# A change to a kernel

A Trainium2 kernel in Tile. Each change is traced through the code before it is run; then its result is given, and at the end why.

## The inputs

From the reference program:

~~~python
kernel_name = 'mk_conv_seq_d2_conv_nchw128_22acc5'
~~~

The reference program's inputs, by name, type and shape:

~~~text
x: float32 [4, 128, 128, 128]
L0_conv_mlp_w1: float32 [256, 128]
L0_conv_mlp_b1: float32 [256]
L0_conv_mlp_w2: float32 [128, 256]
L0_conv_mlp_b2: float32 [128]
L0_conv_in_proj_w: float32 [512, 128]
L0_conv_conv_w: float32 [256, 1, 4]
L0_conv_conv_b: float32 [256]
L0_conv_x_proj_w: float32 [40, 256]
L0_conv_dt_proj_w: float32 [256, 8]
L0_conv_dt_proj_b: float32 [256]
L0_conv_A_log: float32 [256, 16]
L0_conv_D: float32 [256]
L0_conv_out_proj_w: float32 [128, 256]
L0_conv_gn_w: float32 [128]
L0_conv_gn_b: float32 [128]
L1_conv_gn_gamma: float32 [256]
L1_conv_gn_beta: float32 [256]
L1_conv_agg_w: float32 [128, 256]
L1_conv_agg_b: float32 [128]
L1_conv_wg_w: float32 [4, 128]
L1_conv_wg_b: float32 [4]
L1_conv_filt_w: float32 [4, 128, 128, 65, 2]
L1_conv_residual_weight: float32 []
~~~

## The kernel

This version passes the check below.

~~~python
from collections import defaultdict
from contextlib import ExitStack
from functools import partial
from types import SimpleNamespace
import concourse.bass as bass
import concourse.tile as tile
from concourse import mybir
from concourse._compat import with_exitstack
F32 = mybir.dt.float32
AF = mybir.ActivationFunctionType
ALU = mybir.AluOpType
AX = mybir.AxisListType
PSUM = bass.MemoryType.PSUM
DRAM = bass.MemoryType.DRAM
P = 128
T = 512
DG = 32
SQ = 4
NP = 16
CC = 8
EPS = 1e-5
@with_exitstack
def kernel_body(ctx: ExitStack, tc: tile.TileContext, a: dict, out: bass.AP):
    nc = tc.nc
    x = a["x"]
    B, C, H, W = x.shape
    L = H * W
    NCH = L // T
    DI = a["mlp_w1T"].shape[1]
    NH = DI // P
    NS = (a["x_wT"].shape[1] - a["dt_wT"].shape[0]) // 2
    NG = NS // SQ
    ND = P // DG
    R = a["dt_wT"].shape[0]
    NX = R + 2 * NS
    KC = a["conv_wT"].shape[0]
    HALO = KC - 1
    WF = W // 2 + 1
    NF = a["wg_wT"].shape[1]
    cpool = ctx.enter_context(tc.tile_pool(name="const", bufs=1))
    dpool = ctx.enter_context(tc.tile_pool(name="dram", bufs=1, space=DRAM))
    loads = [0]
    def const(name, shape, src):
        t = cpool.tile(shape, F32, tag=name, name=name)
        eng = (nc.sync, nc.scalar)[loads[0] % 2]
        loads[0] += 1
        eng.dma_start(out=t, in_=src)
        return t
    def col(name):
        n = a[name].shape[0] // P
        return const(name, [P, n], a[name].rearrange("(j p) -> p j", p=P))
    w1 = const("w1", [P, DI], a["mlp_w1T"])
    b1 = col("mlp_b1")
    w2 = const("w2", [P, NH, C], a["mlp_w2T"].rearrange("(j p) c -> p j c", p=P))
    b2 = col("mlp_b2")
    win = const("win", [P, 2 * DI], a["in_wT"])
    cb = col("conv_b")
    wx = const("wx", [P, NH, NX], a["x_wT"].rearrange("(j p) r -> p j r", p=P))
    wdt = const("wdt", [R, DI], a["dt_wT"])
    bdt = col("dt_b")
    alog = const("alog", [P, NH * NG * ND], a["alog_q"])
    sel = const("sel", [P, DG], a["c_sel"])
    dvec = col("D")
    wo = const("wo", [P, NH, C], a["out_wT"].rearrange("(j p) c -> p j c", p=P))
    gnw = col("gn_w")
    gnb = col("gn_b")
    ident = const("ident", [P, P], a["c_ident"])
    g0 = const("g0", [P, P], a["c_g0"])
    g1 = const("g1", [P, P], a["c_g1"])
    gam = col("gn_gamma")
    bet = col("gn_beta")
    wagg = const("wagg", [P, 2, C], a["agg_wT"].rearrange("(j p) o -> p j o", p=P))
    bagg = col("agg_b")
    wwg = const("wwg", [P, NF], a["wg_wT"])
    bwg = const("bwg", [P, NF], a["wg_b"].partition_broadcast(P))
    resw = const("resw", [P, 1], a["residual_weight"].partition_broadcast(P))
    eps = cpool.tile([P, 1], F32, tag="eps", name="eps")
    nc.vector.memset(eps, EPS)
    ones = cpool.tile([P, P], F32, tag="ones", name="ones")
    nc.vector.memset(ones, 1.0)
    amat = cpool.tile([P, NH * NG * ND], F32, tag="amat", name="amat")
    nc.scalar.activation(amat, alog, AF.Exp)
    nc.vector.tensor_scalar_mul(amat, amat, -1.0)
    diag = cpool.tile([P, NH, P], F32, tag="diag", name="diag")
    for j in range(NH):
        nc.vector.tensor_scalar_mul(diag[:, j, :], ident, dvec[:, j : j + 1])
    wck = cpool.tile([P, KC, DI], F32, tag="wck", name="wck")
    with tc.tile_pool(name="taps", bufs=1) as taps:
        cwb = taps.tile([P, KC, DI], F32, tag="cwb", name="cwb")
        nc.sync.dma_start(out=cwb, in_=a["conv_wT"].partition_broadcast(P))
        for t in range(KC):
            nc.vector.tensor_mul(wck[:, t, :], win[:, 0:DI], cwb[:, t, :])
    weff0 = cpool.tile([P, C], F32, tag="weff0", name="weff0")
    nc.vector.tensor_scalar_mul(weff0, wagg[:, 0, :], gam[:, 0:1])
    nc.vector.scalar_tensor_tensor(weff0, wagg[:, 1, :], gam[:, 1:2], weff0, ALU.mult, ALU.add)
    bias0 = cpool.tile([P, 1], F32, tag="bias0", name="bias0")
    wts = [cpool.tile([P, NF], F32, tag=f"wts{b}", name=f"wts{b}") for b in range(B)]
    x1 = [dpool.tile([C, H, W], F32, tag=f"x1_{b}", name=f"x1_{b}") for b in range(B)]
    x1flat = [t.rearrange("c h w -> c (h w)") for t in x1]
    xflat = x.rearrange("b c h w -> b c (h w)")
    shared = SimpleNamespace(**{k: v for k, v in locals().items() if k not in ("ctx", "tc")})
    block0(tc, shared)
    block1(tc, shared)
def block0(tc, s):
    nc, B, NCH, NH, NS, NG, ND, R, NX, KC, HALO, C, L, NF, DI = (
        s.nc, s.B, s.NCH, s.NH, s.NS, s.NG, s.ND, s.R, s.NX, s.KC, s.HALO, s.C, s.L, s.NF, s.DI,
    )
    NT = T // P
    with ExitStack() as ctx:
        def pool(name, bufs, **kw):
            return ctx.enter_context(tc.tile_pool(name=name, bufs=bufs, **kw))
        p1 = pool("p1", 1)
        p2 = pool("p2", 2)
        hpool = pool("hb", 4)
        tiny = pool("tiny", 2)
        dbc = pool("dbc", 2, space=DRAM)
        dob = pool("dob", 2, space=DRAM)
        psp = pool("psp", 2, space=PSUM)
        psy = pool("psy", 1, space=PSUM)
        pst = pool("pst", 1, space=PSUM)
        psd = pool("psd", 2, space=PSUM)
        def psum(n):
            return psp.tile([P, T], F32, tag="pp", name=f"pp_{n}")
        pb0 = psum("bias0")
        for j in range(2):
            nc.tensor.matmul(pb0[:, 0:1], s.wagg[:, j, :], s.bet[:, j : j + 1], start=j == 0, stop=j == 1)
        nc.vector.tensor_add(s.bias0, pb0[:, 0:1], s.bagg)
        st = {}
        stats = {}
        outs = {}
        def replicated(ap):
            return ap.rearrange("d (o t) -> o d t", o=1).to_broadcast([SQ, DG, T])
        def pre(k):
            b, i = divmod(k, NCH)
            d = st[k] = {}
            ps = {}
            def load():
                xt = d["xt"] = p1.tile([P, T], F32, tag="xt", name=f"xt_{k}")
                nc.sync.dma_start(out=xt, in_=s.xflat[b, :, i * T : (i + 1) * T])
            def h1_mm():
                for j in range(NH):
                    ps["h", j] = psum(f"h1_{k}_{j}")
                    nc.tensor.matmul(ps["h", j], s.w1[:, j * P : (j + 1) * P], d["xt"], start=True, stop=True)
            def h1_act():
                d["h1"] = p1.tile([P, NH, T], F32, tag="h1", name=f"h1_{k}")
                for j in range(NH):
                    nc.scalar.activation(d["h1"][:, j, :], ps["h", j], AF.Relu, bias=s.b1[:, j : j + 1])
            def xm_mm():
                ps["xm"] = psum(f"xm_{k}")
                for j in range(NH):
                    nc.tensor.matmul(ps["xm"], s.w2[:, j, :], d["h1"][:, j, :], start=j == 0, stop=j == NH - 1)
            def xm_act():
                xm = d["xm"] = p2.tile([P, HALO + T], F32, tag="xm", name=f"xm_{k}")
                if i == 0:
                    nc.vector.memset(xm[:, 0:HALO], 0.0)
                else:
                    nc.scalar.copy(xm[:, 0:HALO], st[k - 1]["xm"][:, T : T + HALO])
                nc.scalar.activation(xm[:, HALO:], ps["xm"], AF.Identity, bias=s.b2)
            def z_mm():
                for j in range(NH):
                    ps["z", j] = psum(f"z_{k}_{j}")
                    w = s.win[:, DI + j * P : DI + (j + 1) * P]
                    nc.tensor.matmul(ps["z", j], w, d["xm"][:, HALO:], start=True, stop=True)
            def z_act():
                d["zs"] = p2.tile([P, NH, T], F32, tag="zs", name=f"zs_{k}", bufs=3)
                for j in range(NH):
                    nc.scalar.copy(d["zs"][:, j, :], ps["z", j])
            def cv_mm(j):
                ps["cv", j] = psum(f"cv_{k}_{j}")
                for t in range(KC):
                    w = s.wck[:, t, j * P : (j + 1) * P]
                    nc.tensor.matmul(ps["cv", j], w, d["xm"][:, t : t + T], start=t == 0, stop=t == KC - 1)
            def silu_act():
                u = d["u"] = p2.tile([P, NH, T], F32, tag="u", name=f"u_{k}")
                for j in range(NH):
                    nc.scalar.activation(u[:, j, :], ps["cv", j], AF.Silu, bias=s.cb[:, j : j + 1])
                nc.scalar.activation(d["zs"], d["zs"], AF.Silu)
            def xd_mm():
                ps["xd"] = psum(f"xd_{k}")
                for j in range(NH):
                    nc.tensor.matmul(
                        ps["xd"][0:NX, :], s.wx[:, j, :], d["u"][:, j, :], start=j == 0, stop=j == NH - 1
                    )
            def xd_act():
                xd = d["xd"] = p2.tile([NX, T], F32, tag="xd", name=f"xd_{k}")
                nc.scalar.copy(xd, ps["xd"][0:NX, :])
                bc = d["bc"] = dbc.tile([2, NS, T], F32, tag="bc", name=f"bc_{k}")
                nc.sync.dma_start(out=bc.rearrange("q s t -> (q s) t"), in_=xd[R:NX, :])
            def bc_load():
                for q, tag in enumerate("BC"):
                    t = d[tag] = p2.tile([P, NG - 1 + q, T], F32, tag=f"r{tag}", name=f"r{tag}_{k}")
                    for g in range(1 - q, NG):
                        rows = d["bc"][q, g * SQ : (g + 1) * SQ, :].rearrange("s (o t) -> s o t", o=1)
                        nc.sync.dma_start(out=t[:, g - 1 + q, :], in_=rows.to_broadcast([SQ, DG, T]))
            def dt_mm():
                for j in range(NH):
                    ps["dt", j] = psum(f"dt_{k}_{j}")
                    nc.tensor.matmul(
                        ps["dt", j], s.wdt[:, j * P : (j + 1) * P], d["xd"][0:R, :], start=True, stop=True
                    )
            def dt_act():
                delta = d["dn"] = p1.tile([P, NH, T], F32, tag="delta", name=f"delta_{k}")
                d["dd"] = dbc.tile([2, DI, T], F32, tag="dd", name=f"dd_{k}")
                for j in range(NH):
                    nc.scalar.activation(delta[:, j, :], ps["dt", j], AF.Softplus, bias=s.bdt[:, j : j + 1])
                for j in range(NH):
                    nc.sync.dma_start(out=d["dd"][0, j * P : (j + 1) * P, :], in_=delta[:, j, :])
            def xd_turn():
                ps["xt"] = turned(f"xdt_{k}")
                for t in range(NT):
                    nc.tensor.transpose(ps["xt"][:, t, 0:NX], d["xd"][:, t * P : (t + 1) * P], s.ident[0:NX, 0:NX])
            def xd_turn_act():
                d["xdt"] = p1.tile([P, NT, NX], F32, tag="xdt", name=f"xdt_{k}")
                nc.scalar.copy(d["xdt"], ps["xt"][:, :, 0:NX])
            def du_turn(h):
                ps["dut"] = turned(f"dut_{k}_{h}")
                for t in range(2):
                    for j in range(NH):
                        at = (2 * h + t) * P
                        nc.tensor.transpose(
                            ps["dut"][:, 2 * t + j, :], d["dn"][:, j, at : at + P], s.ident
                        )
            def bt_act(h, n0, n1):
                if h == n0 == 0:
                    d["bt"] = p2.tile([P, NT, NH * ND, SQ, DG], F32, tag="bt", name=f"bt_{k}")
                for n in range(n0, n1):
                    t, q = divmod(n, SQ)
                    src = ps["dut"][:, 2 * t : 2 * t + 2, :].rearrange("p j (g d) -> p (j g) d", d=DG)
                    nc.scalar.activation(
                        d["bt"][:, 2 * h + t, :, q, :], src, AF.Copy, scale=d["xdt"][:, 2 * h + t, R + q : R + q + 1]
                    )
            def du_pool(j):
                du = d["dn"][:, j, :]
                nc.gpsimd.tensor_tensor(du, du, d["u"][:, j, :], ALU.mult)
                nc.sync.dma_start(out=d["dd"][1, j * P : (j + 1) * P, :], in_=du)
            def rep_load(j):
                for q, tag in enumerate(("delta", "du")):
                    t = d[tag, j] = p2.tile([P, ND, T], F32, tag=f"r{tag}", name=f"r{tag}_{k}_{j}")
                    for g in range(ND):
                        r = j * P + g * DG
                        nc.sync.dma_start(out=t[:, g, :], in_=replicated(d["dd"][q, r : r + DG, :]))
            return [
                (-9, "pe", load), (-7, "pe", h1_mm), (-6, "act", h1_act), (-5, "pe", xm_mm), (-4, "act", xm_act),
                (-3, "pe", z_mm), (-2, "act", z_act), (-1, "pe", partial(cv_mm, 0)), (0, "pe", partial(cv_mm, 1)),
                (2, "act", silu_act), (3, "pe", xd_mm), (4, "act", xd_act), (5, "pe", dt_mm), (5, "act", bc_load),
                (6, "act", dt_act), (7, "pool", partial(du_pool, 0)), (8, "pool", partial(du_pool, 1)),
                (9, "act", partial(rep_load, 0)), (16, "pe", partial(rep_load, 1)),
                (5, "pe", xd_turn), (5, "act", xd_turn_act), (9, "pe", partial(du_turn, 0)),
                (9, "act", partial(bt_act, 0, 0, 2)), (10, "act", partial(bt_act, 0, 2, 4)),
                (11, "act", partial(bt_act, 0, 4, 8)), (12, "pe", partial(du_turn, 1)),
                (12, "act", partial(bt_act, 1, 0, 2)), (13, "act", partial(bt_act, 1, 2, 6)),
                (14, "act", partial(bt_act, 1, 6, 8)),
            ]
        def turned(n):
            return pst.tile([P, NT, P], F32, tag="pt", name=f"pt_{n}")
        def place(r, p):
            return (p - r) % ND
        def dbu(u):
            k, r = divmod(u, NH * NG)
            j, r = divmod(r, NG)
            d = st[k]
            hb = d["hb", j, r] = hpool.tile([P, ND, T], F32, tag="hb", name=f"hb_{k}_{j}_{r}")
            p = 1
            while p < NG:
                m = place(r, p)
                n = min(NG - p, ND - m)
                nc.gpsimd.tensor_tensor(
                    hb[:, p : p + n, :], d["du", j][:, m : m + n, :], d["B"][:, p - 1 : p - 1 + n, :], ALU.mult
                )
                p += n
        def pair(n):
            k, r = divmod(n, NP)
            u, p = divmod(r, ND // 2)
            j, r = divmod(u, NG)
            return k, j, r, 2 * p
        def dbu_turn(n):
            k, j, r, p = pair(n)
            d = st[k]
            ps = d["ps", j, r, p] = psd.tile([P, 2, T], F32, tag="da", name=f"ps_{k}_{j}_{r}_{p}")
            if p == 0:
                for t in range(NT):
                    src = d["bt"][:, t, j * ND + place(r, 0), :, :].rearrange("p s d -> p (s d)")
                    nc.tensor.transpose(ps[:, 0, t * P : (t + 1) * P], src, s.ident)
        def exps(n):
            k, j, r, p = pair(n)
            d = st[k]
            for q in range(2):
                m = place(r, p + q)
                if p + q:
                    da = d["ps", j, r, p][:, q, :]
                else:
                    da = d["da0"] = p2.tile([P, T], F32, tag="da", name=f"da_{k}_{j}_{r}")
                c = (j * NG + p + q) * ND + m
                nc.scalar.activation(da, d["delta", j][:, m, :], AF.Exp, scale=s.amat[:, c : c + 1])
        def scans(n):
            k, j, r, p = pair(n)
            d = st[k]
            hb = d["hb", j, r][:, p : p + 2, :]
            ps = d.pop(("ps", j, r, p))
            dve = p > 0 and not (k % 2 and j == 1 and r == 2)
            last = d["last", j, r, p] = tiny.tile([P, 2], F32, tag=f"st{j}_{r}_{p}", name=f"st_{k}_{j}_{r}_{p}")
            h = ps if dve else p2.tile([P, 2, T], F32, tag="h", name=f"h_{k}_{j}_{r}_{p}")
            for q in range(2):
                da, b = (ps, hb[:, q, :]) if p + q else (d.pop("da0"), ps[:, q, :])
                da = da[:, q, :] if p + q else da
                init = 0.0 if k % NCH == 0 else st[k - 1]["last", j, r, p][:, q : q + 1]
                nc.vector.tensor_tensor_scan(h[:, q, :], da, b, init, ALU.mult, ALU.add)
            eng = nc.vector if dve else nc.gpsimd
            eng.tensor_tensor(hb, h, d["C"][:, p : p + 2, :], ALU.mult)
            nc.scalar.copy(last, h[:, :, T - 1])
        def sums(u):
            k, r = divmod(u, NH * NG)
            j, r = divmod(r, NG)
            d = st[k]
            if r == 0:
                y = d["y", j] = psy.tile([P, T], F32, tag="y", name=f"y_{k}_{j}")
                nc.tensor.matmul(y, s.diag[:, j, :], d["u"][:, j, :], start=True, stop=False)
            y = d["y", j]
            for p in range(ND):
                m = place(r, p)
                nc.tensor.matmul(
                    y[m * DG : (m + 1) * DG, :], s.sel, d["hb", j, r][:, p, :], start=False, stop=r == NG - 1
                )
        def post(k):
            b, i = divmod(k, NCH)
            d = st[k]
            def gate(j):
                nc.vector.tensor_mul(d["zs"][:, j, :], d["zs"][:, j, :], d["y", j])
            def o_mm():
                d["po"] = psum(f"o_{k}")
                for j in range(NH):
                    nc.tensor.matmul(d["po"], s.wo[:, j, :], d["zs"][:, j, :], start=j == 0, stop=j == NH - 1)
            def o_act():
                if i == 0:
                    stats[b] = tiny.tile([P, NCH, 6], F32, tag="stats", name=f"stats_{b}")
                    outs[b] = dob.tile([C, L], F32, tag="ob", name=f"ob_{b}")
                d["o"] = p2.tile([P, T], F32, tag="o", name=f"o_{k}", bufs=3)
                nc.scalar.copy(d["o"], d["po"])
                nc.sync.dma_start(out=outs[b][:, i * T : (i + 1) * T], in_=d["o"])
            def o_stats():
                nc.vector.bn_stats(stats[b][:, i, :], d["o"])
                st.pop(k - 1, None)
            return [
                (26, "gate", partial(gate, 0)), (34, "gate", partial(gate, 1)), (35, "pe", o_mm), (36, "act", o_act),
                (50, "dve", o_stats),
            ]
        def group_norm(b, mat, which, stat, at, then):
            g = {}
            def small(n, m=1):
                g[n] = tiny.tile([P, m], F32, tag=n, name=f"{n}_{which}_{b}")
                return g[n]
            def aggregate():
                nc.vector.bn_aggr(small("mv", 2), stat().rearrange("p n q -> p (n q)"))
            def mean_mm():
                ps = g["ps"] = psum(f"gm_{which}_{b}")
                nc.tensor.matmul(ps[:, 0:1], mat, g["mv"][:, 0:1], start=True, stop=True)
            def spread_act():
                mv = g["mv"]
                nc.scalar.copy(small("mean"), g["ps"][:, 0:1])
                q = small("q")
                nc.scalar.activation(q, mv[:, 0:1], AF.Square, scale=-1.0, bias=g["mean"])
                nc.scalar.activation(q, q, AF.Identity, bias=mv[:, 1:2])
            def var_mm():
                ps = g["ps"] = psum(f"gv_{which}_{b}")
                nc.tensor.matmul(ps[:, 0:1], mat, g["q"], start=True, stop=True)
            def root_act():
                nc.scalar.activation(small("rstd"), g["ps"][:, 0:1], AF.Sqrt, bias=s.eps)
            def invert():
                nc.vector.reciprocal(g["rstd"], g["rstd"])
                then(g["mean"], g["rstd"])
            return [
                (at, "dve", aggregate), (at, "end", mean_mm), (at + 1, "act", spread_act), (at + 3, "pe", var_mm),
                (at + 3, "act", root_act), (at + 3, "dve", invert),
            ]
        def finish(b):
            g = {}
            def start(mean, rstd):
                for n in ("scale", "bias"):
                    g[n] = tiny.tile([P, 1], F32, tag=n, name=f"{n}_{b}")
                nc.scalar.activation(g["scale"], s.gnw, AF.Identity, scale=rstd)
                nc.scalar.activation(g["bias"], mean, AF.Identity, scale=g["scale"])
                nc.scalar.activation(g["bias"], g["bias"], AF.Identity, scale=-1.0, bias=s.gnb)
                g["stat"] = tiny.tile([P, NCH, 6], F32, tag="stats1", name=f"stats1_{b}")
            def norm_load(i):
                xr = g["x", i] = p2.tile([P, T], F32, tag="xr", name=f"xr_{b}_{i}")
                o = g["o", i] = p2.tile([P, T], F32, tag="o", name=f"of_{b}_{i}", bufs=3)
                nc.sync.dma_start(out=xr, in_=s.xflat[b, :, i * T : (i + 1) * T])
                nc.sync.dma_start(out=o, in_=outs[b][:, i * T : (i + 1) * T])
            def norm_act(i):
                nc.scalar.activation(g["o", i], g["o", i], AF.Silu, bias=g["bias"], scale=g["scale"])
            def norm_mm(i):
                g["px", i] = psum(f"xr_{b}_{i}")
                nc.tensor.matmul(g["px", i], s.ident, g.pop(("x", i)), start=True, stop=True)
            def norm_dve(i):
                o = g.pop(("o", i))
                nc.vector.tensor_add(o, o, g.pop(("px", i)))
                nc.vector.bn_stats(g["stat"][:, i, :], o)
                nc.sync.dma_start(out=s.x1flat[b][:, i * T : (i + 1) * T], in_=o)
            def middle(mean, rstd):
                g["mean"] = mean
                g["weff"] = tiny.tile([P, C], F32, tag="weff", name=f"weff_{b}")
                nc.scalar.activation(g["weff"], s.weff0, AF.Identity, scale=rstd)
                g["acc"] = tiny.tile([P, NCH], F32, tag="acc", name=f"acc_{b}")
            def bias_mm():
                g["ps"] = psum(f"bv_{b}")
                nc.tensor.matmul(g["ps"][:, 0:1], g["weff"], g["mean"], start=True, stop=True)
            def bias_act():
                g["bv"] = tiny.tile([P, 1], F32, tag="bv", name=f"bv_{b}")
                nc.scalar.activation(g["bv"], g["ps"][:, 0:1], AF.Identity, scale=-1.0, bias=s.bias0)
            def agg_load(i):
                x1 = g["x1", i] = p2.tile([P, T], F32, tag="xr", name=f"x1_{b}_{i}")
                nc.sync.dma_start(out=x1, in_=s.x1flat[b][:, i * T : (i + 1) * T])
            def agg_mm(i):
                ps = g["pa", i] = psum(f"agg_{b}_{i}")
                nc.tensor.matmul(ps, g["weff"], g.pop(("x1", i)), start=True, stop=True)
            def agg_act(i):
                ps = g.pop(("pa", i))
                nc.scalar.activation(ps, ps, AF.Relu, bias=g["bv"], accum_out=g["acc"][:, i : i + 1])
            def pool_dve():
                g["pooled"] = tiny.tile([P, 1], F32, tag="pooled", name=f"pooled_{b}")
                nc.vector.reduce_sum(g["pooled"], g["acc"], axis=AX.X)
            def pool_act():
                g["pbc"] = tiny.tile([P, P], F32, tag="pbc", name=f"pbc_{b}")
                nc.scalar.activation(g["pbc"], s.ones, AF.Identity, scale=g["pooled"])
            def logits_mm():
                g["ps"] = psum(f"lg_{b}")
                nc.tensor.matmul(g["ps"][:, 0:NF], g["pbc"], s.wwg, start=True, stop=True)
            def logits_dve():
                lg = g["lg"] = tiny.tile([P, NF], F32, tag="lg", name=f"lg_{b}")
                mx = g["mx"] = tiny.tile([P, 1], F32, tag="mx", name=f"mx_{b}")
                nc.vector.scalar_tensor_tensor(lg, g["ps"][:, 0:NF], 1.0 / L, s.bwg, ALU.mult, ALU.add)
                nc.vector.reduce_max(mx, lg, axis=AX.X)
            def softmax_act():
                mx, lg = g["mx"], g["lg"]
                nc.scalar.mul(mx, mx, -1.0)
                total = g["total"] = tiny.tile([P, 1], F32, tag="total", name=f"total_{b}")
                nc.scalar.activation(lg, lg, AF.Exp, bias=mx, accum_out=total)
            def softmax_dve():
                nc.vector.reciprocal(g["total"], g["total"])
            def weights_act():
                nc.scalar.activation(s.wts[b], g["lg"], AF.Identity, scale=g["total"])
            todo = group_norm(b, s.g0, 0, lambda: stats[b], NP + 7, start)
            for i in range(NCH):
                c = (2 + i // 2) * NP
                r = i % 2
                todo += [
                    (c - 3 + r, "pe", partial(norm_load, i)), (c + 2, "act", partial(norm_act, i)),
                    (c + 7, "pe", partial(norm_mm, i)), (c + 8, "gate", partial(norm_dve, i)),
                ]
            c += NP
            todo += group_norm(b, s.g1, 1, lambda: g["stat"], c - 8, middle)
            todo += [(c - 4, "pe", bias_mm), (c - 4, "act", bias_act)]
            for i in range(NCH):
                todo += [
                    (c + 4, "dve", partial(agg_load, i)), (c + 7, "pe", partial(agg_mm, i)),
                    (c + 8, "act", partial(agg_act, i)),
                ]
                c += NP * (i % 2)
            return todo + [
                (c, "dve", pool_dve), (c + 1, "act", pool_act), (c + 4, "pe", logits_mm), (c + 4, "dve", logits_dve),
                (c + 5, "act", softmax_act), (c + 6, "dve", softmax_dve), (c + 7, "act", weights_act),
            ]
        n_chunks = B * NCH
        todo = defaultdict(list)
        for k in range(n_chunks):
            for at, phase, f in pre(k) + post(k):
                todo[at + (k - 1) * NP, phase].append(f)
        for b in range(B):
            for at, phase, f in finish(b):
                todo[at + (b + 1) * NCH * NP, phase].append(f)
        for n in range(n_chunks * NP):
            todo[n - 1, "exps"].append(partial(exps, n))
            todo[n - 1, "turn"].append(partial(dbu_turn, n))
            todo[n, "scans"].append(partial(scans, n))
            if n % 2 == 0:
                todo[n - 2, "dbu"].append(partial(dbu, n // 2))
            else:
                todo[n + 2, "sums"].append(partial(sums, n // 2))
        slots = [n for n, _ in todo]
        with tc.manual_schedule():
            for n in range(min(slots), max(slots) + 1):
                for phase in ("sums", "turn", "pe", "exps", "act", "pool", "dbu", "gate", "scans", "dve", "end"):
                    for f in todo[n, phase]:
                        f()
def block1(tc, s):
    nc, B, C, H, W, WF, NF = s.nc, s.B, s.C, s.H, s.W, s.WF, s.NF
    filt = s.a["filt_w"].rearrange("f c h w q -> h f c (w q)")
    with ExitStack() as ctx:
        def pool(name, bufs, **kw):
            return ctx.enter_context(tc.tile_pool(name=name, bufs=bufs, **kw))
        p1 = pool("fc", 1)
        p2 = pool("f2", 2)
        p3 = pool("f3", 3)
        psa = pool("psa", 2, space=PSUM)
        psx = pool("psx", 2, space=PSUM)
        psz = pool("psz", 2, space=PSUM)
        pso = pool("pso", 2, space=PSUM)
        def const(name, shape):
            t = p1.tile(shape, F32, tag=name, name=name)
            nc.sync.dma_start(out=t, in_=s.a[name])
            return t
        fh = const("c_fh", [H, 2 * H])
        fwr = const("c_fwr", [W, 2 * WF])
        fwi = const("c_fwi", [W, 2 * WF])
        ihc = const("c_ihc", [H, H])
        ihs = const("c_ihs", [H, H])
        iw = const("c_iw", [W, W])
        def load(c0):
            ft = p2.tile([H, NF, CC, 2 * WF], F32, tag="ft", name=f"ft_{c0}")
            for f in range(NF):
                nc.sync.dma_start(out=ft[:, f], in_=filt[:, f, c0 : c0 + CC, :])
            return ft
        def load_x(c0, b):
            xt = p3.tile([H, CC, W], F32, tag="xt1", name=f"xt1_{c0}_{b}", bufs=4)
            nc.sync.dma_start(out=xt, in_=s.x1[b][c0 : c0 + CC].rearrange("c h w -> h c w"))
            return xt
        def forward(c0, b, ft, xt):
            n = f"{c0}_{b}"
            wb = p2.tile([H, CC, 2 * WF], F32, tag="wb", name=f"wb_{n}")
            nc.vector.tensor_scalar_mul(wb, ft[:, 0], s.wts[b][0:H, 0:1])
            for f in range(1, NF):
                nc.vector.scalar_tensor_tensor(wb, ft[:, f], s.wts[b][0:H, f : f + 1], wb, ALU.mult, ALU.add)
            xs = p2.tile([H, CC, 2, WF], F32, tag="xs", name=f"xs_{n}")
            for m in range(0, CC, 2):
                pa = psa.tile([W, 2, 2 * H], F32, tag="pa", name=f"pa_{n}_{m}")
                for q in range(2):
                    nc.tensor.matmul(pa[:, q, :], xt[:, m + q, :], fh, start=True, stop=True)
                sa = p3.tile([W, 2, 2 * H], F32, tag="sa", name=f"sa_{n}_{m}")
                nc.scalar.copy(sa, pa)
                px = psx.tile([H, 2, 2 * WF], F32, tag="px", name=f"px_{n}_{m}")
                for q in range(2):
                    nc.tensor.matmul(px[:, q, :], sa[:, q, 0:H], fwr, start=True, stop=False)
                    nc.tensor.matmul(px[:, q, :], sa[:, q, H:], fwi, start=False, stop=True)
                nc.scalar.copy(xs[:, m : m + 2].rearrange("h c q k -> h c (q k)"), px)
            return wb, xs
        def multiply(c0, b, wb, xs):
            n = f"{c0}_{b}"
            def t(tag, k=WF):
                return p2.tile([H, CC, k], F32, tag=tag, name=f"{tag}_{n}")
            wv = wb.rearrange("h c (k q) -> h c k q", q=2)
            wre, wim = wv[:, :, :, 0], wv[:, :, :, 1]
            sq = p2.tile([H, CC, 2, WF], F32, tag="sq", name=f"sq_{n}")
            nc.scalar.activation(sq, xs, AF.Square)
            re, im = t("re"), t("im")
            nc.gpsimd.tensor_tensor(re, sq[:, :, 0, :], sq[:, :, 1, :], ALU.subtract)
            nc.vector.scalar_tensor_tensor(im, xs[:, :, 0, :], 2.0, xs[:, :, 1, :], ALU.mult, ALU.mult)
            rr, ii, ri, ir = t("rr"), t("ii"), t("ri"), t("ir")
            nc.gpsimd.tensor_tensor(rr, re, wre, ALU.mult)
            nc.vector.tensor_tensor(ii, im, wim, ALU.mult)
            nc.gpsimd.tensor_tensor(ri, re, wim, ALU.mult)
            nc.vector.tensor_tensor(ir, im, wre, ALU.mult)
            y1, y2 = t("y1", W), t("y2", W)
            nc.vector.tensor_tensor(y1[:, :, 0:WF], rr, ii, ALU.subtract)
            nc.gpsimd.tensor_tensor(y1[:, :, WF:], ri[:, :, 1 : WF - 1], ir[:, :, 1 : WF - 1], ALU.add)
            nc.vector.tensor_tensor(y2[:, :, 0:WF], ri, ir, ALU.add)
            nc.gpsimd.tensor_tensor(y2[:, :, WF:], ii[:, :, 1 : WF - 1], rr[:, :, 1 : WF - 1], ALU.subtract)
            return y1, y2
        def inverse(c0, b, xt, y1, y2):
            n = f"{c0}_{b}"
            ot = p2.tile([H, CC, W], F32, tag="ot", name=f"ot_{n}")
            for m in range(0, CC, 4):
                pz = psz.tile([W, 4, H], F32, tag="pz", name=f"pz_{n}_{m}")
                for q in range(4):
                    nc.tensor.matmul(pz[:, q, :], y1[:, m + q, :], ihc, start=True, stop=False)
                    nc.tensor.matmul(pz[:, q, :], y2[:, m + q, :], ihs, start=False, stop=True)
                sz = p3.tile([W, 4, H], F32, tag="sz", name=f"sz_{n}_{m}")
                nc.scalar.copy(sz, pz)
                po = pso.tile([H, 4, W], F32, tag="po", name=f"po_{n}_{m}")
                for q in range(4):
                    nc.tensor.matmul(po[:, q, :], sz[:, q, :], iw, start=True, stop=True)
                nc.vector.scalar_tensor_tensor(
                    ot[:, m : m + 4], xt[:, m : m + 4], s.resw[0:H], po, ALU.mult, ALU.add
                )
            nc.sync.dma_start(out=s.out[b, c0 : c0 + CC].rearrange("c h w -> h c w"), in_=ot)
        units = [(c0, b) for c0 in range(0, C, CC) for b in range(B)]
        fts = {0: load(0)}
        xts = {units[0]: load_x(*units[0])}
        spectra = {}
        for n in range(len(units) + 1):
            if n + 1 < len(units):
                c0, b = units[n + 1]
                if c0 not in fts:
                    fts[c0] = load(c0)
                xts[c0, b] = load_x(c0, b)
            if n < len(units):
                c0, b = units[n]
                spectra[c0, b] = forward(c0, b, fts[c0], xts[c0, b])
            if n:
                u = units[n - 1]
                y1, y2 = multiply(*u, *spectra.pop(u))
                inverse(*u, xts.pop(u), y1, y2)
def _layout(inputs):
    import numpy as np
    v = {k: np.asarray(x) for k, x in inputs.items()}
    p0 = {k[len("L0_conv_"):]: x for k, x in v.items() if k.startswith("L0_conv_")}
    p1 = {k[len("L1_conv_"):]: x for k, x in v.items() if k.startswith("L1_conv_")}
    _, C, H, W = v["x"].shape
    out = {
        "x": v["x"],
        "mlp_w1T": p0["mlp_w1"].T,
        "mlp_w2T": p0["mlp_w2"].T,
        "in_wT": p0["in_proj_w"].T,
        "conv_wT": p0["conv_w"][:, 0, :].T,
        "alog_q": p0["A_log"].reshape(2, 4, 32, 4, 4).transpose(4, 2, 0, 3, 1).reshape(128, 32),
        "x_wT": p0["x_proj_w"].T,
        "dt_wT": p0["dt_proj_w"].T,
        "dt_b": p0["dt_proj_b"],
        "out_wT": p0["out_proj_w"].T,
        "agg_wT": p1["agg_w"].T,
        "wg_wT": p1["wg_w"].T,
        "residual_weight": p1["residual_weight"].reshape(1),
    }
    for k in ("mlp_b1", "mlp_b2", "conv_b", "D", "gn_w", "gn_b"):
        out[k] = p0[k]
    for k in ("gn_gamma", "gn_beta", "agg_b", "wg_b", "filt_w"):
        out[k] = p1[k]
    def groups(n):
        g = np.arange(C) // (C // n)
        return (g[:, None] == g[None, :]) * (n / C)
    def angle(n, rows, cols):
        return 2 * np.pi * ((np.asarray(rows)[:, None] * np.asarray(cols)[None, :]) % n) / n
    h, w, k = np.arange(H), np.arange(W), np.arange(W // 2 + 1)
    ah, aw, ai = angle(H, h, h), angle(W, w, k), angle(W, k, w)
    twice = np.where((k == 0) | (k == W // 2), 1.0, 2.0)[:, None]
    consts = {
        "c_ident": np.eye(C),
        "c_sel": np.tile(np.eye(32), (4, 1)),
        "c_g0": groups(4),
        "c_g1": groups(16),
        "c_fh": np.concatenate([np.cos(ah), -np.sin(ah)], 1) / np.sqrt(H),
        "c_fwr": np.concatenate([np.cos(aw), -np.sin(aw)], 1) / np.sqrt(W),
        "c_fwi": np.concatenate([np.sin(aw), np.cos(aw)], 1) / np.sqrt(W),
        "c_ihc": np.cos(ah) / np.sqrt(H),
        "c_ihs": -np.sin(ah) / np.sqrt(H),
        "c_iw": np.concatenate([twice * np.cos(ai), -2.0 * np.sin(ai[1:-1])], 0) / np.sqrt(W),
    }
    out |= {k: np.asarray(x, np.float32) for k, x in consts.items()}
    return {k: np.ascontiguousarray(x) for k, x in out.items()}
def kernel(**inputs):
    import numpy as _np
    import concourse.bacc as _bacc
    from concourse.bass_utils import run_bass_kernel_spmd as _run
    nc = _bacc.Bacc("TRN2", target_bir_lowering=False, num_devices=1)
    arrays, args = {}, {}
    for name, v in _layout(inputs).items():
        arrays[f"in_{name}"] = v
        args[name] = nc.dram_tensor(f"in_{name}", v.shape, mybir.dt.from_np(v.dtype), kind="ExternalInput").ap()
    shape = arrays["in_x"].shape
    out = nc.dram_tensor("out_0", shape, F32, kind="ExternalOutput").ap()
    with tile.TileContext(nc) as tc:
        kernel_body(tc, args, out)
    r = _run(nc, [arrays], core_ids=[0])
    return _np.asarray(r.results[0]["out_0"])
~~~

## The check

Each version is built for the chip and then run in the instruction-level simulator with its race detector on. The run must end, and the outputs must be finite and agree with the reference within bounds. A version can fail by a data race, a semaphore race, a deadlock, NaN or inf, wrong values, a read of memory that it has not written, or a refusal by the build. The simulator fills memory that was never written with NaN and refuses most reads of bytes that still belong to an earlier tile. Tile gives a tile its slot at its first write; tiles of one tag take their slots in the order in which the code first writes them, while other ready work may be reordered; a deadlock over slots is found when the kernel is built.

## Change 1, to the kernel above

~~~diff
--- before.py
+++ after.py
@@ -242,14 +242,14 @@
             return [
                 (-9, "pe", load), (-7, "pe", h1_mm), (-6, "act", h1_act), (-5, "pe", xm_mm), (-4, "act", xm_act),
                 (-3, "pe", z_mm), (-2, "act", z_act), (-1, "pe", partial(cv_mm, 0)), (0, "pe", partial(cv_mm, 1)),
-                (2, "act", silu_act), (3, "pe", xd_mm), (4, "act", xd_act), (5, "pe", dt_mm), (5, "act", bc_load),
-                (6, "act", dt_act), (7, "pool", partial(du_pool, 0)), (8, "pool", partial(du_pool, 1)),
-                (9, "act", partial(rep_load, 0)), (16, "pe", partial(rep_load, 1)),
-                (5, "pe", xd_turn), (5, "act", xd_turn_act), (9, "pe", partial(du_turn, 0)),
-                (9, "act", partial(bt_act, 0, 0, 2)), (10, "act", partial(bt_act, 0, 2, 4)),
-                (11, "act", partial(bt_act, 0, 4, 8)), (12, "pe", partial(du_turn, 1)),
-                (12, "act", partial(bt_act, 1, 0, 2)), (13, "act", partial(bt_act, 1, 2, 6)),
-                (14, "act", partial(bt_act, 1, 6, 8)),
+                (2, "act", silu_act), (3, "pe", xd_mm), (4, "act", xd_act), (5, "pe", dt_mm), (5, "pe", xd_turn),
+                (5, "act", bc_load), (6, "act", dt_act), (7, "act", xd_turn_act), (7, "pool", partial(du_pool, 0)),
+                (7, "pool", partial(du_pool, 1)), (8, "turn", partial(du_turn, 0)), (9, "act", partial(rep_load, 0)),
+                (8, "act", partial(bt_act, 0, 0, 3)), (9, "act", partial(bt_act, 0, 3, 4)),
+                (10, "act", partial(bt_act, 0, 4, 7)), (11, "act", partial(bt_act, 0, 7, 8)),
+                (12, "turn", partial(du_turn, 1)), (12, "act", partial(bt_act, 1, 0, 3)),
+                (13, "act", partial(bt_act, 1, 3, 4)), (14, "act", partial(bt_act, 1, 4, 8)),
+                (16, "pe", partial(rep_load, 1)),
             ]
         def turned(n):
             return pst.tile([P, NT, P], F32, tag="pt", name=f"pt_{n}")
@@ -341,7 +341,7 @@
                 nc.vector.bn_stats(stats[b][:, i, :], d["o"])
                 st.pop(k - 1, None)
             return [
-                (26, "gate", partial(gate, 0)), (34, "gate", partial(gate, 1)), (35, "pe", o_mm), (36, "act", o_act),
+                (26, "gate", partial(gate, 0)), (34, "gate", partial(gate, 1)), (36, "pe", o_mm), (36, "act", o_act),
                 (50, "dve", o_stats),
             ]
         def group_norm(b, mat, which, stat, at, then):
~~~

### Trace

1. The diff, in order.
 - Same slots, list position only: `dt_mm`, `xd_turn`, `bc_load`, `dt_act`, and `rep_load` 0 and 1 (tags `rdelta`, `rdu`).
 - `xd_turn_act` moves from (5, act) to (7, act). It reads the `pt` bank and writes `xdt`.
 - `du_pool(1)` moves from (8, pool) to (7, pool). It overwrites `delta[:, 1, :]` and writes DRAM `dd[1]`.
 - `du_turn(0)` moves from (9, pe) to (8, turn), and `du_turn(1)` from (12, pe) to (12, turn). Both write tag `pt`, bufs 1.
 - The `bt_act` pieces become (0: 0-3, 3-4, 4-7, 7-8) at 8, 9, 10, 11 and (1: 0-3, 3-4, 4-8) at 12, 13, 14.
 - `o_mm` moves from (35, pe) to (36, pe), touching tag `pp`, bufs 2.

2. Phase order within a slot is `"sums", "turn", "pe", "exps", "act", "pool", "dbu", "gate", "scans", "dve", "end"`. The absolute slot is `at + (k - 1) * NP`. For k=0, `du_pool` runs at -9 and `du_turn(0)` at -8. For k=5 these are 71 and 72. For k=15 (if it exists) they are 231 and 232.

3. Does `du_turn(0)` read delta instead of delta times u? It reads `d["dn"][:, j, at : at + P]` for both j. `du_pool` writes `du = d["dn"][:, j, :]` in place. Both calls stand in slot 7 pool, ahead of slot 8 turn, so the tracked dependence makes the transposes wait for GpSimd on both halves. The product is the value read.

4. Does the earlier `du_pool(1)` destroy delta before its copy to DRAM? `dt_act` at slot 6 issues `out=d["dd"][0, j * P : ...], in_=delta[:, j, :]` for both j. The overwrite at slot 7 comes later in the code and waits for that DMA's read. `d["u"]` was written at slot 2 and `dd` allocated at slot 6. `rep_load(0)` at 9 reads `dd` rows written at 6 and 7. `rep_load(1)` at 16 also follows both.

5. The single `pt` bank. In order: `xd_turn` writes at 5, `xd_turn_act` reads at 7, `du_turn(0)` takes it at 8 turn, `bt_act` reads at 8, 9, 10 and 11, `du_turn(1)` takes it at 12 turn, and `bt_act` reads at 12, 13 and 14. The next chunk's `xd_turn` is at 21. Does any tile get requested while its predecessor still has a later reader? The last reader of half 0 is `bt_act(0,7,8)` at 11 and turn of 12 follows. No request waits on a later line, and PE and ScalarE are never both let into that bank without an order.

6. Coverage of `bt`. `t, q = divmod(n, SQ)`: n=0,1,2 gives t=0, q=0..2; n=3 gives (0,3); 4..6 gives (1,0..2); 7 gives (1,3). For h=1, ranges 0-3, 3-4 and 4-8 cover the same eight. The allocation test `h == n0 == 0` is true only for (0,0,3), the earliest call, at slot 8. For h=1, n0=0 it reads `1 == 0`, false, so the tile is not replaced. Every (t, q) is written once.

7. Is `xdt` ready before its first use as scale? It is written at 7 act and first used at 8 act. Tile places the wait even on the same engine, which the Trainium skill's page on VectorE treats as needed for same-engine reads after writes. `xdt` has one buffer. Its last reader is at 14, its next write at 23.

8. `bt` has bufs 2. `bt_k` is taken at 16(k-1)+8. The last reader of `bt_{k-2}` is the final p=0 turn of that chunk, n=16(k-2)+14, at slot 16(k-2)+13, which is earlier. The first reader of `bt_k` is `dbu_turn(16k)` at 16k-1, relative 15, and the last writer is at 14. Ordered.

9. Does `du_turn` in phase turn stall a transpose that something it needs depends on? PE at slot 8 holds `du_turn(0)` then `dbu_turn(9)`, and at 12 `du_turn(1)` then `dbu_turn(13)`. Odd n has p=2, so those `dbu_turn` calls issue nothing. `du_turn(0)` waits for GpSimd slot 7, whose queue holds earlier `dbu` and scan products. Those need scans up to slot 6 and operands already produced by earlier lines. The wait points backward, so it forms no cycle.

10. `o_mm` and the `pp` ring. Modulo 16, the ring is: `h1` two tiles from 9 to 10, `xm` from 11 to 12, `z` two from 13 to 14, `cv` at 15 and 0 read at 2, `xd` from 3 to 4, `dt` two from 5 to 6. Formerly `o` was taken at 3 beside `xd`. Now `xd` is taken at 3 and `o` at 4 pe. Two are live and two slots exist. At 4 act the list holds `o_act` of k-2 first, then `xd_act` of k. `o_act` needs `o_mm`, which stands in the pe phase before it and needs a free slot, given back by `silu_act` at 2. At 5 pe, `dt` waits for these two copies, both already earlier.

11. Can `finish` add a third tile at 4? `logits_mm` is at c+4. Its list entry comes after `o_mm`, since the finish loop appends last. With enough batches to overlap it would wait for `o_act`. That copy depends on `o_mm`, and the `xd_act` behind it on `xd_mm`, both before `logits_mm` on PE. PE waits for ScalarE and ScalarE waits for nothing behind `logits_mm`. The passing kernel's slot 9 holds the same kind of wait: `gm` and two `h1` tiles, with `spread_act` later. There, as here, the copy's inputs lie ahead of the waiting matmul.

12. Are `zs` and `o` still intact for the later `o_mm`? `zs` has 3 buffers. `zs_{k+3}` is first written at 16(k+2)-2, and `o_mm` of k now runs at 16k+20, 10 slots earlier. `gate(1)` at 34 precedes 36. `d["po"]` is set in pe before `o_act` in act of the same slot. `o_act` keeps its slot, so `o`, `outs` and `stats` keep their order, and `st.pop(k - 1)` at 50 is later than every use.

13. Shapes, operands and pool sizes are unchanged. PSUM stays at 2 + 1 + 1 + 4 = 8 banks. ScalarE reading `pt` and GpSimd multiplying SBUF tiles remain legal; the Trainium skill's PSUM page bars GpSimd only from PSUM, and `du_pool` touches none.

14. Weighing. The riskiest new access is `du_turn(0)` at slot 8 turn, reading `dn` and reusing the one `pt` bank. It closes on both `du_pool` entries at (7, pool) and on `xd_turn_act` at (7, act). The `o_mm` shift closes on the two-tile count at slot 4. No fault stands, so the forecast is that the version passes.

Verdict before the run: it passes the check (chance of passing: 95 in 100).

### Result

The version deadlocked.

~~~text
DeadlockException: Deadlock detected!
Tile pp_gm_0_1_24517 (needed by I-24518, InstMatmult from kernel.py::356) is waiting for a slot of tag 'pp' of pool 'psp' (bufs=2); all of that tag's slots are held by pp_agg_0_30_24497, pp_agg_0_31_24499.
Tile rdelta_66_1_24726 (needed by I-24727, InstDMACopy from kernel.py::241) is waiting for a slot of tag 'rdelta' of pool 'p2' (bufs=2); all of that tag's slots are held by rdelta_65_1_24324, rdelta_66_0_24562.
If the tiles on a line above must be live at the same time, raise bufs= for their tag or give some of them another tag.
  line 650, in kernel: with tile.TileContext(nc) as tc:
~~~

## Trying a fix

`pp_gm_0_1` waits for a slot held by `pp_agg_0_30` and `pp_agg_0_31`. Batch 0's last `agg_mm` pair stands at 512 + 535 = 1047 (pe), its `agg_act` pair at 1048 (act). Batch 1's `mean_mm` stands at 1024 + 23 = 1047 (end), between them. The change puts `du_turn(0)` of chunk 66 at 1048 (turn) and `bt_act(0, 0, 3)` at 1048 (act), listed before `agg_act`. PE waits in `mean_mm` for `agg_act`; ScalarE waits in `bt_act` for the transposes behind `mean_mm`. `rdelta_66_1` only follows: chunk 65's remaining `exps` sit behind the stalled ScalarE. A repair can free `pp` before `mean_mm`. Moving `agg_act` to slot 7 does so at every batch boundary and keeps the new `bt` timing.

~~~diff
--- before.py
+++ after.py
@@ -454,5 +454,5 @@
                 todo += [
                     (c + 4, "dve", partial(agg_load, i)), (c + 7, "pe", partial(agg_mm, i)),
-                    (c + 8, "act", partial(agg_act, i)),
+                    (c + 7, "act", partial(agg_act, i)),
                 ]
                 c += NP * (i % 2)
~~~

Both `agg_act` calls now follow their `agg_mm` in phase act of slot 7, before `mean_mm` in phase end, so that tile asks only for slots with earlier readers. Ahead of them on ScalarE stand `exps` and `xd_turn_act`, whose inputs come from earlier lines. `bv` is ready at c - 4 and `pool_dve` still comes later. Buffer counts stay. The remaining risk is another full `pp` ring, such as `logits_mm` beside `xd` and the moved `o`; its releasing copies need nothing behind it. Chance of passing: 90 in 100.

The patched version passed the check.

The run confirms that releasing both `pp` slots before `mean_mm` removes the deadlock; the patched version was not run on a chip. It cures the fault and adds no wait that the data does not need. `agg_act` gives up its one-slot distance from `agg_mm`, so ScalarE may wait for TensorE within slot 7. By the same reading, putting `bt_act(0, 0, 3)` back at slot 9 would also break the cycle, giving up part of the change; that was not run. That `rdelta_66_1` only follows was not tested separately.

## Why change 1 failed

The rule that decides the case: where each engine keeps the written order, a slot request may stand before the instruction that frees its slot only if neither that instruction nor anything ahead of it on its own engine needs, directly or through other engines, work queued behind the request. That each engine keeps this order under `tc.manual_schedule()` is read from its name, and the deadlock and its repair agree with it.

Before the change, `du_turn(0)` and its first `bt_act` stood at slot 9, after `agg_act` at 8. The waiting `mean_mm` was already there, but nothing ahead of the release needed a later TensorE instruction.

On a chip. The build stops while the instructions are being ordered, so no program exists and nothing reaches a chip.

The trace in hindsight. Step 9 is right that the wait of `du_turn(0)` on GpSimd points backward, but that does not clear its new place of every cycle. It looked only at `dbu_turn` and GpSimd as neighbours of `du_turn(0)`. It did not look at the previous slot's "end" phase on TensorE, nor at what follows `bt_act` on ScalarE.

Step 10's list of the `pp` ring is false as a full list: among others it left out the pair that `agg_mm` takes at slot 7 and the `gm` tile at 7 end. Step 14's "No fault stands" is false for the same reason. Both were printed: `(c + 7, "pe", partial(agg_mm, i))`, `(c + 8, "act", partial(agg_act, i))` and `group_norm(b, s.g0, 0, lambda: stats[b], NP + 7, start)`.

Step 11 tested a third tile only at slots 4 and 9. Its comparison with slot 9 holds for the second group norm (`c - 8`), but the first group norm's `gm` falls at 7. Its test of what the releasing copy's queue holds was the right one, applied to the wrong place. The patched version makes that wait at slot 7 point backward.

To carry over. When an operation moves within a manually ordered schedule, list every user of each small slot ring at its old and new residues and in the slots beside them, including batch-end work that overlaps the next batch. Then, for each slot request that waits, check that neither the releasing instruction nor anything ahead of it on its engine needs, directly or through other engines, something queued behind the waiting one.
